# A change to a kernel

A Trainium2 kernel in raw Bass. Each change is traced through the code before it is run; then its result is given, and at the end why.

## The inputs

From the reference program:

~~~python
kernel_name = 'mk_seq_preln_d2_jaxref_r8_e9e58f'
~~~

The reference program's inputs, by name, type and shape:

~~~text
L0_attn_x: float32 [16, 256, 128]
L0_attn_Wq: float32 [128, 128]
L0_attn_bq: float32 [128]
L0_attn_Wk: float32 [128, 128]
L0_attn_bk: float32 [128]
L0_attn_Wv: float32 [128, 128]
L0_attn_bv: float32 [128]
L0_attn_Wg: float32 [128, 128]
L0_attn_bg: float32 [128]
L0_attn_Wo: float32 [128, 128]
L0_attn_bo: float32 [128]
L0_attn_gamma: float32 [128]
L0_attn_beta: float32 [128]
L0_ffn_gate_w: float32 [128, 64]
L0_ffn_gate_b: float32 [64]
L0_ffn_w1: float32 [64, 128, 512]
L0_ffn_b1: float32 [64, 512]
L0_ffn_w2: float32 [64, 512, 128]
L0_ffn_b2: float32 [64, 128]
L1_attn_W_kv_down: float32 [128, 128]
L1_attn_W_k_up: float32 [128, 128]
L1_attn_W_v_up: float32 [128, 128]
L1_attn_W_q: float32 [128, 128]
L1_attn_W_q_rope: float32 [128, 32]
L1_attn_W_k_rope: float32 [128, 32]
L1_attn_W_o: float32 [128, 128]
L1_ffn_Wr: float32 [8, 128]
L1_ffn_W1: float32 [8, 512, 128]
L1_ffn_W2: float32 [8, 128, 256]
~~~

## The kernel

This version passes the check below. Parts that the changes do not touch are left out, as marked.

~~~python
from contextlib import ExitStack
import numpy as np
import concourse.bass as bass
from concourse import mybir
ALU = mybir.AluOpType
ACT = mybir.ActivationFunctionType
AX = mybir.AxisListType
F32 = mybir.dt.float32
BF16 = mybir.dt.bfloat16
U32 = mybir.dt.uint32
U8 = mybir.dt.uint8
P = 128
B, T = 16, 256
NTOK = B * T
NT = NTOK // P
GT = 4
GN = GT * P
NG = NT // GT
GB = GN // T
# ... lines 20 to 29 left out
NH, HD, DR = 16, 8, 32
SCORE_SCALE = float(1.0 / np.sqrt(HD + DR))
ND = NH // 2
RD = 4
KR = 3 * DR
# ... lines 35 to 38 left out
E1, K1, F1 = 8, 2, 256
# ... lines 40 to 51 left out
class Chain:
    def __init__(self, eng, sem, group, n, base=0, first=0):
        self.eng, self.sem, self.base, self.n, self.k = eng, sem, group * n + base, n, first
    def __call__(self, ins):
        self.k += 1
        ins.then_inc(self.sem, 1)
        self.eng.wait_ge(self.sem, self.base + self.k)
    def end(self, last=None):
        last = self.n if last is None else last
        assert self.k == last, (self.k, last)
def after(g, n):
    return not isinstance(g, int) or g >= n
def within(g, n):
    return not isinstance(g, int) or g < n
# ... lines 66 to 87 left out
def build(nc, x, first_w, first_b, w1, b1t, w2, b2, second_w, W1t, W2t, out, const, masks, rope):
    with ExitStack() as ctx:
        def sb(name, shape, dt=F32):
            return ctx.enter_context(nc.sbuf_tensor("sb_" + name, shape, dt))
        def sem(name):
            return ctx.enter_context(nc.semaphore(name))
# ... lines 94 to 98 left out
        pairbank = [ctx.enter_context(nc.psum_tensor(f"banks{i}", [P, 1024], F32)) for i in range(2)]
        bank = [pairbank[i // 2][:, i % 2 * 512:(i % 2 + 1) * 512] for i in range(4)]
        bank += [ctx.enter_context(nc.psum_tensor(f"bank{i}", [P, 512], F32)) for i in range(4, 8)]
        X = sb("X", [P, NT, P])
# ... lines 103 to 106 left out
        ident = cst[:, 0:128]
        iota_e = cst[:, 256:320]
        mask_sb = sb("mask_sb", [P, NL, GT, P // 2], U8)
        tri = sb("tri", [P, P], BF16)
        ones = sb("ones", [P, P], BF16)
# ... lines 112 to 131 left out
        def eb(name, shape, dt=F32):
            return early.enter_context(nc.sbuf_tensor("sb_" + name, shape, dt))
# ... lines 134 to 156 left out
        r0 = eb("r0", [P, GT, K0])
# ... lines 158 to 167 left out
        gT = eb("gT", [P, 2, HC, P])
        b1T = eb("b1T", [P, E0, HC])
# ... lines 170 to 180 stand in the diff
        maskk = sb("maskk", [P, 2, P], BF16)
        gates = sb("gates", [P, NT, K0])
        gsum = sb("gsum", [P, NT])
        gidx = sb("gidx", [P, 2, GT, K0], U32)
# ... lines 185 to 205 stand in the diff
        xgT = sb("xgT", [P, GN])
        lg1 = sb("lg1", [P, GT, E1])
        best1 = sb("best1", [P, GT, 8])
        ix1 = sb("ix1", [P, GT, 8], U32)
        ixa = sb("ixa", [P, NT, K1])
# ... lines 211 to 221 stand in the diff
        ntile = sb("ntile", [P, E1])
        tend = sb("tend", [P, E1])
# ... lines 224 to 261 left out
        s_w2c, s_pre = sem("s_w2c"), sem("s_pre")
        s_gexp, s_gsub = sem("s_gexp"), sem("s_gsub")
        s_gat = [sem("s_gat0"), sem("s_gat1")]
# ... lines 265 to 274 stand in the diff
        s_shift = [sem(f"s_shift{i}") for i in range(RD)]
# ... lines 276 to 282 stand in the diff
        s_sg, s_ac, s_acTp, s_acT, s_ydp, s_yd = (sem(n) for n in "s_sg s_ac s_acTp s_acT s_ydp s_yd".split())
# ... lines 284 to 288 left out
        def stands_alone(eng):
            eng.sem_inc(s_step, 1)
# ... lines 291 to 293 left out
        def _(sp):
            sp.dma_start(X[:, 0:GT, :], x[0:GN, :].rearrange("(t p) d -> p t d", p=P)).then_inc(s_x, 16)
            for dst, src in ((cst[:], const[:, :]), (wa[:], first_w[:, :]), (ba[:], first_b.partition_broadcast(P)),
                             (mask_in[:], masks.rearrange("p (l n) -> p l n", l=NL))):
                sp.dma_start(dst, src).then_inc(s_const, 16)
            sp.dma_start(X[:, GT:NT, :], x[GN:NTOK, :].rearrange("(t p) d -> p t d", p=P)).then_inc(s_xmore, 16)
# ... lines 300 to 305 left out
            for a in range(8):
                sp.dma_start(z1[4 * a:4 * a + 4].rearrange("a p n -> p a n"), zrow[:].unsqueeze(1).broadcast_to([P, 4, 8 * PX])).then_inc(s_zero1, 16)
# ... lines 308 to 311 left out
            def weights(pair, i):
                e = pair * 2
                sp.dma_start(w1r[:, 2 * i:2 * i + 2, :], w1[bass.ds(e, 2)].rearrange("e d h -> d e h")).then_inc(s_w[i], 16)
                sp.dma_start(w2r[:, 2 * i:2 * i + 2].rearrange("p e c d -> p (e c) d"),
                             w2[bass.ds(e, 2)].rearrange("e (c p) d -> p (e c) d", p=P)).then_inc(s_w[i], 16)
            def slots(pair, q):
                sp.dma_start(xs[:, q, :], slots_in[bass.ds(pair * P, P), :]).then_inc(s_xs[q], 16)
            def store(pair, q):
                sp.wait_ge(s_ys, pair + 1)
                sp.dma_start(slots_out[bass.ds(pair * P, P), :], ys[:, q, :]).then_inc(s_yo[q], 16)
# ... lines 322 to 324 left out
            for p in range(2):
                sp.wait_ge(s_scat[p], 16 * GT * K0 * (NG // 2))
# ... lines 327 to 345 left out
            for dst, src in ((wc[:], second_w[:, :]), (rope_sb[:], rope[:, :])):
                sp.dma_start(dst, src).then_inc(s_w2c, 16)
            sp.wait_ge(s_pre, 1)
            for r in range(2):
                sp.dma_start(SK[KM + r:KM + r + 1].bitcast(F32), onerow[:]).then_inc(s_ones1, 16)
            sp.wait_ge(s_xa, 1)
            sp.dma_start(w1d[:], W1t.rearrange("p (e n) -> p e n", e=E1)).then_inc(s_wd, 16)
            sp.dma_start(w2d[:], W2t.rearrange("p (e c n) -> p e c n", e=E1, c=2)).then_inc(s_wd, 16)
            def write_parts(grp, side):
                g, p = grp.g, grp.par
                sp.wait_ge((s_ql, s_kl)[side], g + 1)
                for r, src in enumerate(((qkh, qkh, qkl), (qkh, qkl, qkh))[side]):
                    sp.dma_start(parts[p, side, r * HD:(r + 1) * HD].rearrange("d h n -> (d h) n"),
                                 src[:, side].bitcast(F32)).then_inc(s_parts, 16)
            def fill(grp, i):
# ... lines 361 to 373 stand in the diff
                sp.wait_ge(s_mT, g * ND + i + 1)
                for h in range(2):
                    sp.dma_start(SQ[KM + h:KM + h + 1, 2 * r:2 * r + 2, :].bitcast(F32), mT[8 * h:8 * h + 8, i % 2, :]
# ... lines 377 to 386 left out
            for p in range(2):
                sp.wait_ge(s_scat1[p], 16 * GT * K1 * (NG // 2))
            sp.wait_ge(s_zero1, 16 * 8)
            sp.wait_ge(s_tiles, 1)
            def tile_in(t, q):
                row = sp.value_load(tli[0:1, 1, bass.ds(t, 1)], min_val=0, max_val=E1 * REG - P)
                sp.dma_start(xd[:, q, :], rows1_in[bass.ds(row, P), :]).then_inc(s_xs[q], 16)
# ... lines 394 to 415 left out
            def result(g):
                sp.wait_ge(s_fin, g + 1)
                sp.dma_start(out_t[:, bass.ds(g * GT, GT), :], X[:, bass.ds(g * GT, GT), :]).then_inc(s_out, 16)
# ... lines 419 to 426 left out
            sp.wait_ge(s_out, 16 * NG)
        @block.gpsimd
        def _(pool):
# ... lines 430 to 435 left out
            def residuals(grp):
# ... lines 437 to 440 left out
                pool.tensor_tensor(xb[:, grp.par], xn[:, grp.par], bo_b.unsqueeze(1).broadcast_to([P, GT, P]),
                                   ALU.add).then_inc(s_xnb, 1)
                xt = X[:, bass.ds(g * GT, GT), :]
                pool.tensor_tensor(xt, xt, beta_b.unsqueeze(1).broadcast_to([P, GT, P]), ALU.add).then_inc(s_xnb, 1)
# ... lines 445 to 458 left out
            def gather0(grp):
                if after(grp.g, 2):
                    pool.wait_ge(s_radd, grp.g - 1)
                pool.tensor_copy(gidx[:, grp.par, :, 0:K0], gslot[:, bass.ds(grp.g * GT, GT), :]).then_inc(s_gidx, 1)
# ... lines 463 to 474 left out
            def scatter1(grp):
                g, p = grp.g, grp.par
                pool.wait_ge(s_row1, g + 1)
                for k in range(K1):
                    if k:
                        pool.wait_ge(s_scat1[p], 16 * GT * (K1 * grp.half + k))
                    stands_alone(pool)
                    pool.tensor_copy(xg[:, p, :, P], places[:, k, bass.ds(g * GT, GT)]).then_inc(s_place, 1)
                    pool.wait_ge(s_place, K1 * g + k + 1)
# ... lines 484 to 501 left out
        def _(act):
            act.wait_ge(s_const, 16 * NCONST)
            def norm_in(grp):
                act.wait_ge(s_xnTp, grp.g + 1)
                act.activation(xnT[:], bank[0][:], ACT.Copy).then_inc(s_xnT, 1)
# ... lines 507 to 515 left out
            def cross(grp):
                act.wait_ge(s_cross, grp.g + 1)
                act.activation(AXT[:], bank[4][:, 0:GB * P].rearrange("p (b n) -> p b n", b=GB), ACT.Copy).then_inc(s_axt, 1)
            def attended(grp):
                act.wait_ge(s_av, grp.g + 1)
                act.activation(OT[:], bank[5][:], ACT.Copy).then_inc(s_ot, 1)
            def router_in0(grp):
                act.wait_ge(s_xfTp, grp.g + 1)
                act.activation(xfT[:], bank[7][:], ACT.Copy).then_inc(s_xfT, 1)
# ... lines 525 to 530 left out
            with act.Fori(1, NPAIR // 2) as j:
                for p in range(2):
# ... lines 533 to 544 stand in the diff
                act.wait_ge((s_q1p, s_kp)[side], grp.g + 1)
                act.activation(qkh[:, side], bank[2][:], ACT.Copy).then_inc((s_qh, s_kh)[side], 1)
            def values_in(grp):
                act.wait_ge(s_v1p, grp.g + 1)
                act.activation(V1[:, grp.par, :, :, 0:HD], bank[2][:].rearrange("p (t h d) -> p t h d", t=GT, h=NH), ACT.Copy).then_inc(s_v1, 1)
            def shift_rows(grp, i):
                act.wait_ge(s_mTp, grp.g * ND + i + 1)
                if after(grp.g, 1) or i >= 2:
                    r = (i - 2) % RD
                    act.wait_ge(s_shift[r], 64 * grp.g + (32 * (1 + (i - 2) // RD) if i >= 2 else 0))
                act.activation(mT[:, i % 2, :], bank[7][0:16, 0:P], ACT.Copy).then_inc(s_mT, 1)
# ... lines 556 to 558 left out
            def raw_out(grp, i):
                act.wait_ge(s_pv, grp.g * (ND // 2) + i // 2 + 1)
                act.activation(raw[:], bank[6][:], ACT.Copy).then_inc(s_raw, 1)
            def attended_in(grp):
                act.wait_ge(s_attTp, grp.g + 1)
                act.activation(attT[:], bank[3][:], ACT.Copy).then_inc(s_attT, 1)
            def router_in(grp):
                act.wait_ge(s_xgTp, grp.g + 1)
                act.activation(xgT[:], bank[3][:], ACT.Copy).then_inc(s_xgT, 1)
            def some(i, lo, hi):
                def stage(grp):
                    for n in range(lo, hi):
                        exponentials(grp, i, n)
# ... lines 572 to 579 stand in the diff
                slots_of += [some(i, 0, 2)]
                if i % 2 == 0:
                    slots_of.append(((lambda k: lambda grp: raw_out(grp, k))((i - 1) % ND), 2 if i else 3))
                slots_of += [(shifts(k), lag), some(i, 2, 4)] + more.get(i, [])
# ... lines 584 to 586 left out
            def d_in(t, p):
                act.wait_ge(s_xsTp, NPAIR + t + 1)
                act.activation(xdT[:, p], bank[p][:, 0:P], ACT.Copy).then_inc(s_xsT, 1)
# ... lines 590 to 592 left out
            def d_out(t, p, q, wait):
# ... lines 594 to 596 left out
                act.activation(yd[:, q], bank[6 + p][:, 0:P], ACT.Copy).then_inc(s_yd, 1)
# ... lines 598 to 615 left out
        def _(dve):
# ... lines 617 to 625 left out
            dve.memset(ones[:], 1.0).then_inc(s_tri, 1)
            dve.wait_ge(s_tri, 2)
            def variance(i, link, src):
# ... lines 629 to 636 left out
                dve.tensor_scalar(ve[:, i, :], mv[:, i, :, 1], EPS, None, ALU.add).then_inc(s_ve[i], 1)
# ... lines 638 to 652 left out
            def norm(grp):
# ... lines 654 to 657 left out
                normalize(0, grp, X[:, bass.ds(g * GT, GT), :], xn[:, p]).then_inc(s_xn, 1)
            def values(grp):
# ... lines 660 to 663 left out
                dve.tensor_tensor(V[:, p], bank[3][:].rearrange("p (t n) -> p t n", t=GT),
                                  bv_b.unsqueeze(1).broadcast_to([P, GT, P]), ALU.add).then_inc(s_ve_, 1)
            def diagonal(grp):
# ... lines 667 to 670 left out
                dve.tensor_tensor(q, q, gg, ALU.mult).then_inc(s_upd, 1)
                if after(g, 2):
                    dve.wait_ge(s_av, g - 1)
                dve.tensor_tensor(AD[:, p].rearrange("p (t n) -> p t n", t=GT), bank[6][:].rearrange("p (t n) -> p t n", t=GT),
                                  ident.unsqueeze(1).broadcast_to([P, GT, P]), ALU.mult).then_inc(s_aev, 1)
                dve.wait_ge(s_aev, g * NLP + 1)
            def level(grp, lo, hi):
# ... lines 678 to 680 left out
                for lv in range(lo, hi):
# ... lines 682 to 684 left out
                    if m < 64:
# ... lines 686 to 688 left out
                        dve.tensor_tensor(blocks(k, m)[:, :, 0], blocks(k, m)[:, :, 0],
                                          t3[:, :, 1:2].broadcast_to([P, GN // m // 2, m]), ALU.mult).then_inc(s_upd, 1)
# ... lines 691 to 723 left out
            def post_c(grp):
# ... lines 725 to 727 left out
                normalize(2, grp, X[:, bass.ds(g * GT, GT), :], xf[:, p]).then_inc(s_xf, 1)
# ... lines 729 to 754 left out
            def place(grp):
# ... lines 756 to 762 left out
                dve.sem_inc(s_posr, 1)
# ... lines 764 to 772 left out
                dve.sem_inc(s_slot, 1)
# ... lines 774 to 784 left out
            def turn(pair, i):
                p = i % 2
                dve.wait_ge(s_hTp, pair + 1)
                dve.tensor_tensor(hT[:, p].rearrange("p c (e s) -> p c e s", e=2),
                                  bank[3 + p][:].rearrange("p (c e s) -> p c e s", c=HC, e=2),
                                  b1T[:, bass.ds(2 * pair, 2), :].rearrange("p e c -> p c e").unsqueeze(3).broadcast_to([P, HC, 2, CAP]),
                                  ALU.add).then_inc(s_hT, 1)
            def outputs(pair, i, lap):
# ... lines 793 to 796 left out
                dve.tensor_tensor(ys[:, q], bank[5 + i % 2][:, 0:P],
                                  b2_b[:, bass.ds(pair, 1)].rearrange("p o d -> p (o d)"), ALU.add).then_inc(s_ys, 1)
# ... lines 799 to 821 left out
            dve.memset(ones8[:], 1.0)
# ... lines 823 to 830 stand in the diff
                last = dve.tensor_scalar(maskk[:, h], Y[:, 0], -MASKED, MASKED, ALU.mult, ALU.add)
            link(last)
            link(dve.memset(V1[:, :, :, :, HD:HD + 1], 1.0))
            dve.sem_inc(s_pre, 1)
            link(dve.tensor_tensor(gates[:], top0[:], top0[:, :, 0:1].broadcast_to([P, NT, K0]), ALU.subtract))
            dve.sem_inc(s_gsub, 1)
            dve.wait_ge(s_gexp, 1)
            link(dve.tensor_reduce(gsum[:], gates[:], AX.X, ALU.add))
            link(dve.reciprocal(gsum[:], gsum[:]))
            link(dve.tensor_tensor(gates[:], gates[:], gsum[:].unsqueeze(2).broadcast_to([P, NT, K0]), ALU.mult))
# ... lines 841 to 846 stand in the diff
                dve.wait_ge(s_gat[p], 16 * GT * K0 * (grp.half + 1))
                for k in range(lo, hi):
                    for t in range(GT):
                        xt = X[:, bass.ds(g * GT + t, 1), :].rearrange("p o d -> p (o d)")
# ... lines 851 to 853 left out
                if hi == K0:
                    dve.sem_inc(s_radd, 1)
                link.end(hi)
            def combined_stats(grp):
                link = Chain(dve, c_C, grp.g, 5, first=3)
                variance(3, link, X[:, bass.ds(grp.g * GT, GT), :])
                link.end()
            def combined_norm(grp):
# ... lines 862 to 890 stand in the diff
            def maxima(grp, i, h):
# ... lines 892 to 922 stand in the diff
                link = Chain(dve, c_R, g, 3)
                dve.wait_ge(s_wo1, g + 1)
                xt = X[:, bass.ds(g * GT, GT), :]
                link(dve.tensor_tensor(xt, xt, bank[3][:].rearrange("p (t n) -> p t n", t=GT), ALU.add))
                dve.sem_inc(s_x3, 1)
                variance(4, link, xt)
                link.end()
            def output_norm(grp):
                g, p = grp.g, grp.par
                if after(g, 2):
                    dve.wait_ge(s_scat1[p], 16 * GT * K1 * grp.half)
# ... lines 934 to 940 stand in the diff
                for t in range(GT):
                    last = dve.max(best1[:, t, :], lg1[:, t, :])
                link(last)
                dve.tensor_copy(gt1[:, bass.ds(g * GT, GT), :], best1[:, :, 0:K1])
                for t in range(GT):
                    last = dve.max_index(ix1[:, t, :], best1[:, t, :], lg1[:, t, :])
# ... lines 947 to 970 stand in the diff
                dve.sem_inc(s_row1, 1)
                link.end()
# ... lines 973 to 976 left out
            def side(stage, which):
# ... lines 978 to 986 stand in the diff
                k, lag = next_duo(i, 2)
# ... lines 988 to 994 left out
            dve.sem_inc(s_gsub, 1)
            dve.wait_ge(s_tot, 1)
# ... lines 997 to 1010 left out
            dve.sem_inc(s_tiles, 1)
# ... lines 1012 to 1015 left out
            dve.sem_inc(s_tiles, 1)
            link.end()
            def d_act(t, p):
                dve.wait_ge(s_sg, t + 1)
                dve.tensor_tensor(ac[:, p], bank[2 + p][:, 0:F1], sg[:, p], ALU.mult).then_inc(s_ac, 1)
# ... lines 1021 to 1060 left out
        def _(pe):
# ... lines 1062 to 1141 left out
            def earlier0(grp):
# ... lines 1143 to 1146 left out
                for t in range(GT):
                    dst = bank[7][:, 256 + t * E0:256 + (t + 1) * E0]
# ... lines 1149 to 1158 left out
            def tokens_in(pair, i, lap):
                p, q = i % 2, i % NQ
                pe.wait_ge(s_xs[q], 16 * (lap * (PAIRS // NQ) + i // NQ + 1))
                pe.transpose(bank[7 * p][:, 0:P], xs[:, q, :], ident).then_inc(s_xsTp, 1)
# ... lines 1163 to 1204 left out
                pairs(lap)
            pairs(NROUND - 1, last_lap=True)
# ... lines 1207 to 1212 stand in the diff
                if after(g, 1):
                    pe.wait_ge(s_v1, g)
# ... lines 1215 to 1246 stand in the diff
                    bk = bank[b]
                    keys = SK[0:KM, 2 * r + h, :].rearrange("p (b c n) -> p b c n", b=GB, c=2)[:, b, ::-1, :]
# ... lines 1249 to 1253 left out
                                     skip_group_check=True)
                last.then_inc(s_max, 1)
# ... lines 1256 to 1262 stand in the diff
                    pe.wait_ge(s_norm, 2 * turned_pairs(g, i))
                pe.transpose(bank[7][0:16, 0:P], ms[:, i % 2, :].bitcast(F32), ident).then_inc(s_mTp, 1)
            def scores(grp, i, n):
                g, r = grp.g, i % RD
# ... lines 1267 to 1270 left out
                if n == 0:
                    pe.wait_ge(s_shift[r], 64 * g + (32 if i < RD else 64))
# ... lines 1273 to 1279 left out
            def values(grp, i):
                g, p = grp.g, grp.par
                pe.wait_ge(s_exp, (g * ND + i + 1) * 4)
                if i == 0:
                    pe.wait_ge(s_v1, g + 1)
# ... lines 1285 to 1297 left out
            def turn_values(grp, m):
# ... lines 1299 to 1301 left out
                pe.wait_ge(s_mT, g * ND + (2 * m + 4 if m < 3 or within(g, NG - 1) else ND))
# ... lines 1303 to 1309 stand in the diff
                pe.wait_ge(s_norm, 2 * (g + 1) * (ND // 2))
                if after(g, 1):
                    pe.wait_ge(s_row1, g)
                for t in range(GT):
                    last = pe.transpose(bank[3][:, t * P:(t + 1) * P], att[:, t, :], ident)
                last.then_inc(s_attTp, 1)
# ... lines 1316 to 1327 stand in the diff
            def logits1(grp):
                pe.wait_ge(s_xgT, grp.g + 1)
                for t in range(GT):
                    last = pe.matmul(bank[3][:, t * E1:(t + 1) * E1], xgT[:, t * P:(t + 1) * P], wr_sb[:], start=True, stop=True)
                last.then_inc(s_lg1, 1)
            def earlier1(grp):
                g = grp.g
# ... lines 1335 to 1347 stand in the diff
                        scores(grp, i, n)
                return stage, 2
# ... lines 1350 to 1356 stand in the diff
                slots_of += [some_scores(i, 0, 2), ((lambda k: lambda grp: values(grp, k))((i - 1) % ND), 2 if i else 3),
                             on(i, 1, turn_maxima), on(i, 2, max_scores, 0), some_scores(i, 2, 4)]
                if i % 2 == 0:
                    slots_of.append(((lambda m: lambda grp: turn_values(grp, m))((i // 2 - 1) % (ND // 2)), 2 if i else 3))
# ... lines 1361 to 1367 stand in the diff
                p = q % 2
                pe.wait_ge(s_xs[q], 16 * (NPAIR // NQ + lap + 1))
                pe.transpose(bank[p][:, 0:P], xd[:, q, 0:P], ident).then_inc(s_xsTp, 1)
# ... lines 1371 to 1411 left out
def constants():
# ... lines 1413 to 1421 left out
    for level, m in enumerate(LEVELS):
        j = np.arange(P)[:, None]
        i = np.array([i for i in range(P) if i // m % 2 == 1])[None]
        masks[:, level] = (j // m % 2 == 0) & (i // m == j // m + 1)
# ... lines 1426 to 1432 stand in the diff
        return w.reshape(P, NH, HD).transpose(0, 2, 1).reshape(P, NH * HD)
    def swapped(w):
        return np.concatenate([w[:, DR // 2:], w[:, :DR // 2]], 1)
# ... lines 1436 to 1438 left out
    out["first_b"] = np.concatenate([a["L0_attn_" + n] for n in ("bv", "bo", "gamma", "beta")] + [a["L0_ffn_gate_b"]])
    for n in ("w1", "w2", "b2"):
# ... lines 1441 to 1448 stand in the diff
    return {n: np.ascontiguousarray(v) for n, v in out.items()}
# ... lines 1450 to 1459 left out
~~~

## The check

Each version is built for the chip and then run in the instruction-level simulator with its race detector on. The run must end, and the outputs must be finite and agree with the reference within bounds. A version can fail by a data race, a semaphore race, a deadlock, NaN or inf, wrong values, a read of memory that it has not written, or a refusal by the build. The simulator fills memory that was never written with NaN and refuses most reads of bytes that still belong to an earlier tile. The race detector takes semaphore waits and drains, with what follows from them, as order. Queue order serves between TensorE's matmuls and transposes, except in the row-tile case below; on another engine it does not order a compute instruction's write after an earlier compute instruction's read, whatever the distance. It also counts as data races, when nothing orders them, two engines on one PSUM bank and 32-partition quadrant, reads included; two matmuls from different row tiles of one tiling mode into one bank and quadrant; and two Pool instructions in which different Q7 cores both read or both write the same 16 partitions, the cores being counted from each operand's start partition. A wait on an engine's compute instruction covers its earlier compute instructions. Most reads of SBUF or PSUM bytes last written under another tensor's name are refused, padding included.

## Change 1, to the kernel above

~~~diff
--- before.py
+++ after.py
@@ -170,11 +170,15 @@
         b2_b = eb("b2_b", [P, NPAIR, P])
         ys = eb("ys", [P, NQ, P])
         early.close()
-        wc = sb("wc", [P, 5 * P + 4 * DR + E1])
-        wkvd_sb, wku_sb, wvu_sb, wq1_sb, wo1_sb = (wc[:, i * P:(i + 1) * P] for i in range(5))
-        wqr_sb, wkr_sb = (wc[:, 5 * P + 2 * DR * i:5 * P + 2 * DR * (i + 1)] for i in range(2))
-        wr_sb = wc[:, 5 * P + 4 * DR:]
-        rope_sb = sb("rope", [2 * DR, T])
+        wc = sb("wc", [P, 6 * P + 4 * DR + E1])
+        wkvd_sb, wq1_sb, wo1_sb, half_sum = (wc[:, i * P:(i + 1) * P] for i in range(4))
+        wup_sb = wc[:, 4 * P:6 * P + 2 * DR]
+        wqr_sb = wc[:, 6 * P + 2 * DR:6 * P + 4 * DR]
+        wr_sb = wc[:, 6 * P + 4 * DR:]
+        wkvdT = sb("wkvdT", [P, P])
+        wf = sb("wf", [P, 2 * P + 4 * DR])
+        wk_sb1, wv_sb1, wrope_sb = (wf[:, i * P:(i + 1) * P] for i in range(3))
+        rope_sb = sb("rope", [P, T])
         identb = sb("identb", [P, P], BF16)
         ones8 = sb("ones8", [P, E1])
         maskq = sb("maskq", [P, 2, P], BF16)
@@ -185,21 +189,21 @@
         R = sb("R", [P, 2, GT * K0, P])
         xa = sb("xa", [P, GT, P])
         xaT = sb("xaT", [P, GN])
-        ckvT = sb("ckvT", [P, GN])
         qkh = sb("qkh", [P, 2, GN], F32R)
         qkl = sb("qkl", [P, 2, GN], F32R)
-        rt = sb("rt", [DR, 2, GN])
-        rp = sb("rp", [KR, 2, GN], F32R)
+        rt = sb("rt", [P, GN])
+        rh = sb("rh", [P, GN], F32R)
+        rl = sb("rl", [P, GN], F32R)
         SQ = sb("SQ", [P, 2 * RD, GN], F32R)
         SK = sb("SK", [P, 2 * RD, GN], F32R)
         V1 = sb("V1", [P, 2, GT, NH, 32])
-        mx = sb("mx", [P, 2, 2, GB, 2])
+        mx = sb("mx", [P, 2, 2, GB, 3])
         ms = sb("ms", [P, 2, 2 * 8], F32R)
         mT = sb("mT", [2 * 8, 2, P])
         onerow = sb("onerow", [2 * RD, GN])
         PT = sb("PT", [P, 2, 4, 384])
         raw = sb("raw", [P, GN])
-        rec = sb("rec", [P, 4, 4])
+        rec = sb("rec", [P, 2, 4, GB])
         att = sb("att", [P, GT, P])
         attT = sb("attT", [P, GN])
         xg = sb("xg", [P, 2, GT, PX])
@@ -211,11 +215,10 @@
         posa = sb("posa", [P, NT, K1])
         oh1 = sb("oh1", [P, GT, K1, E1])
         ohp1 = sb("ohp1", [P, GT, K1, E1])
-        M1 = sb("M1", [P, GT, E1])
-        M1b = sb("M1b", [P, GT, E1], BF16)
-        gcnt1 = sb("gcnt1", [P, E1])
-        count1 = sb("count1", [P, E1])
-        count1b = sb("count1b", [P, E1], BF16)
+        M1 = sb("M1", [P, E1, GT + 1])
+        M1b = sb("M1b", [P, E1, GT], BF16)
+        before1 = sb("before1", [P, E1, GT + 1], BF16)
+        within1 = sb("within1", [P, E1, GT + 1])
         srow1 = sb("srow1", [P, 2, GT, K1], U32)
         w1d = sb("w1d", [P, E1, 2 * F1])
         w2d = sb("w2d", [P, E1, 2, P])
@@ -265,10 +268,10 @@
         s_radd, s_gidx = sem("s_radd"), sem("s_gidx")
         s_ve += [sem("s_ve3"), sem("s_ve4")]
         s_rs += [sem("s_rs3"), sem("s_rs4")]
-        (s_xa, s_xaTp, s_xaT, s_ckvp, s_ckv, s_q1p, s_qh, s_ql, s_qr, s_rq, s_kp, s_kh, s_kl, s_v1p, s_v1, s_kr, s_rk,
+        (s_xa, s_xaTp, s_xaT, s_foldp, s_fold, s_q1p, s_qh, s_ql, s_ropep, s_rt, s_kp, s_kh, s_kl, s_v1p, s_v1, s_rot, s_rh, s_rl,
          s_parts, s_max, s_maxr, s_ms, s_mTp, s_mT, s_st, s_exp, s_pv, s_raw, s_rawTp, s_norm,
          s_attTp, s_attT, s_wo1, s_x3, s_xg, s_xgTp, s_xgT, s_lg1, s_M1, s_pos1, s_row1) = (
-            sem(n) for n in ("s_xa s_xaTp s_xaT s_ckvp s_ckv s_q1p s_qh s_ql s_qr s_rq s_kp s_kh s_kl s_v1p s_v1 s_kr s_rk "
+            sem(n) for n in ("s_xa s_xaTp s_xaT s_foldp s_fold s_q1p s_qh s_ql s_ropep s_rt s_kp s_kh s_kl s_v1p s_v1 s_rot s_rh s_rl "
                              "s_parts s_max s_maxr s_ms s_mTp s_mT s_st s_exp s_pv s_raw s_rawTp s_norm "
                              "s_attTp s_attT s_wo1 s_x3 s_xg s_xgTp s_xgT s_lg1 s_M1 s_pos1 s_row1").split())
         s_fill = [sem(f"s_fill{i}") for i in range(RD)]
@@ -276,7 +279,7 @@
         s_scat1 = [sem("s_scat1_0"), sem("s_scat1_1")]
         s_put = s_scat + s_scat1
         put_from = [16 * GT * K0 * (NG // 2)] * 2 + [16 * GT * K1 * (NG // 2)] * 2
-        c_C, c_N, c_R, c_T, c_Q = (sem(n) for n in ("c_C", "c_N", "c_R", "c_T", "c_Q"))
+        c_C, c_R, c_T, c_Q = (sem(n) for n in ("c_C", "c_R", "c_T", "c_Q"))
         s_fin1 = sem("s_fin1")
         s_tot, s_tiles = sem("s_tot"), sem("s_tiles")
         s_wd, s_xmore, s_place, s_dest = (sem(n) for n in ("s_wd", "s_xmore", "s_place", "s_dest"))
@@ -361,13 +364,15 @@
                 g, p, r = grp.g, grp.par, i % RD
                 if i == 0:
                     sp.wait_ge(s_parts, 96 * (g + 1))
-                    sp.wait_ge(s_rk, g + 1)
+                    sp.wait_ge(s_rl, g + 1)
                 if after(g, 1) or i >= RD:
                     sp.wait_ge(s_st, 4 * (g * ND + i - RD + 1))
+                if i < RD:
+                    for S, r0, n, src in ((SQ, 0, 2 * DR, rh[0:2 * DR]), (SQ, 2 * DR, DR, rl[0:DR]),
+                                          (SK, 0, DR, rl[2 * DR:3 * DR]), (SK, DR, 2 * DR, rh[2 * DR:4 * DR])):
+                        sp.dma_start(S[r0:r0 + n, 2 * r:2 * r + 2, :].bitcast(F32), src.bitcast(F32).unsqueeze(1).broadcast_to([n, 2, GN])
+                                     ).then_inc(s_fill[r], 16)
                 for side, S in ((0, SQ), (1, SK)):
-                    if i < RD:
-                        sp.dma_start(S[0:KR, 2 * r:2 * r + 2, :].bitcast(F32),
-                                     rp[:, side].bitcast(F32).unsqueeze(1).broadcast_to([KR, 2, GN])).then_inc(s_fill[r], 16)
                     sp.dma_start(S[KR:KM, 2 * r:2 * r + 2, :].bitcast(F32), parts[p, side, :, 2 * i:2 * i + 2, :]).then_inc(s_fill[r], 16)
             def shift(grp, i):
                 g, r = grp.g, i % RD
@@ -533,12 +538,20 @@
                     gelus(2 * j + p, p)
             act.wait_ge(s_gsub, 1)
             act.activation(gates[:], gates[:], ACT.Exp).then_inc(s_gexp, 1)
+            act.wait_ge(s_foldp, 1)
+            act.activation(wkvdT[:], bank[2][:, 0:P], ACT.Copy).then_inc(s_fold, 1)
+            act.wait_ge(s_foldp, 2)
+            act.activation(wf[:, 0:2 * P + 2 * DR], bank[3][:, 0:2 * P + 2 * DR], ACT.Copy).then_inc(s_fold, 1)
             def norm1_in(grp):
                 act.wait_ge(s_xaTp, grp.g + 1)
                 act.activation(xaT[:], bank[2][:], ACT.Copy).then_inc(s_xaT, 1)
-            def latent(grp):
-                act.wait_ge(s_ckvp, grp.g + 1)
-                act.activation(ckvT[:], bank[2][:], ACT.Copy).then_inc(s_ckv, 1)
+            def rope_upper(grp):
+                g = grp.g
+                if after(g, 1):
+                    for r in range(RD):
+                        act.wait_ge(s_fill[r], 128 * g - 32)
+                act.wait_ge(s_rot, g + 1)
+                act.activation(rh[:], bank[3][:], ACT.Copy).then_inc(s_rh, 1)
             def upper(grp, side):
                 if after(grp.g, 1):
                     act.wait_ge(s_parts, 96 * grp.g)
@@ -572,8 +585,8 @@
                 return stage, 2
             def shifts(i):
                 return lambda grp: shift_rows(grp, i)
-            more = {0: [(norm1_in, 1), (attended_in, 3)], 1: [(latent, 1)], 2: [(lambda grp: upper(grp, 0), 1)],
-                    3: [(lambda grp: upper(grp, 1), 1)], 4: [(values_in, 1)], 5: [(router_in, 3)]}
+            more = {0: [(norm1_in, 1), (attended_in, 3)], 1: [(lambda grp: upper(grp, 0), 1)],
+                    3: [(lambda grp: upper(grp, 1), 1), (rope_upper, 1)], 4: [(values_in, 1)], 5: [(router_in, 3)]}
             slots_of = []
             for i in range(ND):
                 k, lag = next_duo(i, 1)
@@ -823,8 +836,9 @@
             dve.tensor_copy(identb[:], ident)
             for h in range(2):
                 dve.tensor_scalar(maskq[:, h], cst[:, 128:256], MASKED, None, ALU.mult)
-            dve.memset(count1[:], 0.0)
-            dve.memset(count1b[:], 0.0)
+            dve.memset(M1[:, :, 0:1], 0.0)
+            dve.memset(within1[:, :, 0:1], 0.0)
+            dve.memset(within1[:, :, 1:GT + 1], 1.0)
             dve.memset(V1[:], 0.0)
             link(dve.tensor_tensor(Y[:, 0], cst[:, 128:256], ident, ALU.add))
             for h in range(2):
@@ -841,6 +855,7 @@
             link(dve.tensor_tensor(gates[:], gates[:], valid[:], ALU.mult))
             link.end()
             dve.wait_ge(s_w2c, 32)
+            dve.tensor_copy(wf[:, 2 * P + 2 * DR:], wqr_sb).then_inc(s_fold, 1)
             def combine(grp, lo, hi):
                 g, p = grp.g, grp.par
                 link = Chain(dve, c_C, g, 5, first=lo)
@@ -862,29 +877,13 @@
                 if after(grp.g, 1):
                     dve.wait_ge(s_xaTp, grp.g)
                 normalize(3, grp, X[:, bass.ds(grp.g * GT, GT), :], xa[:]).then_inc(s_xa, 1)
-            def rotate(grp, side):
-                g = grp.g
-                link = Chain(dve, c_N, g, 8, first=4 * side)
-                dve.wait_ge((s_qr, s_kr)[side], g + 1)
-                for h in range(2):
-                    last = dve.tensor_tensor(rt[:, h].rearrange("p (b t) -> p b t", b=GB),
-                                      bank[3][h * DR:(h + 1) * DR, :].rearrange("p (b t) -> p b t", b=GB),
-                                      rope_sb[h * DR:(h + 1) * DR, :].unsqueeze(1).broadcast_to([DR, GB, T]), ALU.mult)
-                link(last)
-            def rotated(grp, side):
-                g = grp.g
-                link = Chain(dve, c_N, g, 8, first=4 * side + 1)
-                if side == 0 and after(g, 1):
-                    for r in range(RD):
-                        dve.wait_ge(s_fill[r], 96 * g - 32)
-                link(dve.tensor_tensor(rt[:, 0], rt[:, 0], rt[:, 1], ALU.add))
-                for r in ((0, 1), (0, 2))[side]:
-                    last = dve.tensor_copy(rp[r * DR:(r + 1) * DR, side], rt[:, 0])
-                link(last)
-                r = (2, 1)[side]
-                link(dve.tensor_tensor(rp[r * DR:(r + 1) * DR, side], rt[:, 0], rp[0:DR, side].bitcast(F32), ALU.subtract))
-                dve.sem_inc((s_rq, s_rk)[side], 1)
-                link.end(4 * side + 4)
+            def rotate(grp):
+                dve.wait_ge(s_ropep, grp.g + 1)
+                dve.tensor_tensor(rt[:].rearrange("p (b t) -> p b t", b=GB), bank[3][:].rearrange("p (b t) -> p b t", b=GB),
+                                  rope_sb[:].unsqueeze(1).broadcast_to([P, GB, T]), ALU.mult).then_inc(s_rt, 1)
+            def rope_lower(grp):
+                dve.wait_ge(s_rh, grp.g + 1)
+                dve.tensor_tensor(rl[:], bank[3][:], rh[:].bitcast(F32), ALU.subtract).then_inc(s_rl, 1)
             def lower(grp, side):
                 dve.wait_ge((s_qh, s_kh)[side], grp.g + 1)
                 dve.tensor_tensor(qkl[:, side], bank[2][:], qkh[:, side].bitcast(F32), ALU.subtract).then_inc((s_ql, s_kl)[side], 1)
@@ -892,31 +891,30 @@
                 u = grp.g * ND + i
                 m = mx[:, i % 2]
                 dve.wait_ge(s_max, u * 2 + h + 1)
-                for c, lo, hi in ((0, P, 2 * P), (1, 2 * P, 4 * P)):
-                    last = dve.tensor_reduce(m[:, h, :, c], pairbank[0][:].rearrange("p (b n) -> p b n", b=GB)[:, :, lo:hi], AX.X, ALU.max)
-                last.then_inc(s_maxr, 1)
+                dve.tensor_reduce(m[:, h], pairbank[0][:].rearrange("p (b c n) -> p b c n", b=GB, c=4)[:, :, 1:4, :], AX.X, ALU.max
+                                  ).then_inc(s_maxr, 1)
                 if h == 1:
                     dve.wait_ge(s_maxr, u * 2 + 2)
-                    mm = m.rearrange("p h b c -> p (h b c)")
-                    dve.tensor_scalar(ms[:, i % 2, 0:8], mm, -1.0, None, ALU.mult).then_inc(s_ms, 1)
-                    dve.wait_ge(s_ms, 2 * u + 1)
-                    dve.scalar_tensor_tensor(ms[:, i % 2, 8:16], mm, -1.0, ms[:, i % 2, 0:8].bitcast(F32), ALU.mult, ALU.subtract).then_inc(s_ms, 1)
+                    mm = m.rearrange("p h b c -> p (h b) c")
+                    upper, lower = (ms[:, i % 2, 8 * j:8 * j + 8].rearrange("p (a c) -> p a c", c=2) for j in range(2))
+                    dve.tensor_tensor(mm[:, :, 1], mm[:, :, 1], mm[:, :, 2], ALU.max).then_inc(s_ms, 1)
+                    dve.wait_ge(s_ms, 3 * u + 1)
+                    dve.tensor_scalar(upper, mm[:, :, 0:2], -1.0, None, ALU.mult).then_inc(s_ms, 1)
+                    dve.wait_ge(s_ms, 3 * u + 2)
+                    dve.scalar_tensor_tensor(lower, mm[:, :, 0:2], -1.0, upper.bitcast(F32), ALU.mult, ALU.subtract).then_inc(s_ms, 1)
             def divide(grp, m):
                 g = grp.g
                 n = g * (ND // 2) + m
                 dve.wait_ge(s_rawTp, n + 1)
                 if m == 0 and after(g, 1):
                     dve.wait_ge(s_attTp, g)
-                v5 = bank[7][:].rearrange("p (u c h b d) -> p u c h b d", u=2, c=2, h=2, b=2)
-                dve.reciprocal(rec[:], bank[7][:].rearrange("p (u j d) -> p u j d", u=4, j=4)[:, :, :, HD]).then_inc(s_norm, 1)
+                v4 = bank[7][:].rearrange("p (c j b d) -> p c j b d", c=2, j=4, b=GB)
+                dve.reciprocal(rec[:].rearrange("p c j b -> p (c j b)"), bank[7][:].rearrange("p (a d) -> p a d", d=32)[:, :, HD]).then_inc(s_norm, 1)
                 dve.wait_ge(s_norm, 2 * n + 1)
-                r5 = rec[:].rearrange("p (u c) (h b) -> p u c h b", u=2, h=2)
                 for c in range(2):
-                    for b in range(2):
-                        h0 = 4 * m * HD
-                        last = dve.tensor_tensor(
-                            att[:, 2 * b + c, h0:h0 + 4 * HD].rearrange("p (u h d) -> p u h d", u=2, h=2),
-                            v5[:, :, c, :, b, 0:HD], r5[:, :, c, :, b].unsqueeze(3).broadcast_to([P, 2, 2, HD]), ALU.mult)
+                    last = dve.tensor_tensor(
+                        att[:, c::2, 4 * m * HD:4 * (m + 1) * HD].rearrange("p b (j d) -> p j b d", j=4),
+                        v4[:, c, :, :, 0:HD], rec[:, c].unsqueeze(3).broadcast_to([P, 4, GB, HD]), ALU.mult)
                 last.then_inc(s_norm, 1)
             def output_stats(grp):
                 g = grp.g
@@ -934,7 +932,7 @@
                 normalize(4, grp, X[:, bass.ds(g * GT, GT), :], xg[:, p, :, 0:P]).then_inc(s_xg, 1)
             def choose1(grp):
                 g, p = grp.g, grp.par
-                link = Chain(dve, c_Q, g, 11)
+                link = Chain(dve, c_Q, g, 9)
                 dve.wait_ge(s_lg1, g + 1)
                 link(dve.tensor_copy(lg1[:], bank[3][:, 0:GT * E1].rearrange("p (t e) -> p t e", t=GT)))
                 stands_alone(dve)
@@ -947,24 +945,24 @@
                 link(last)
                 ixg, posg = ixa[:, bass.ds(g * GT, GT), :], posa[:, bass.ds(g * GT, GT), :]
                 link(dve.tensor_copy(ixg, ix1[:, :, 0:K1]))
-                for t in range(GT):
-                    last = dve.tensor_tensor(oh1[:, t], iota_e[:, 0:E1].unsqueeze(1).broadcast_to([P, K1, E1]),
-                                         ixa[:, bass.ds(g * GT + t, 1), :].rearrange("p o k -> p (o k)").unsqueeze(2).broadcast_to([P, K1, E1]), ALU.is_equal)
-                link(last)
-                dve.tensor_tensor(M1b[:], oh1[:, :, 0], oh1[:, :, 1], ALU.add).then_inc(s_M1, 1)
-                link(dve.tensor_reduce(gcnt1[:], oh1[:].rearrange("p t k e -> p e (t k)"), AX.X, ALU.add))
-                link.end(6)
+                link(dve.tensor_tensor(oh1[:].rearrange("p t k e -> p (t k) e"), iota_e[:, 0:E1].unsqueeze(1).broadcast_to([P, GT * K1, E1]),
+                                       ixg.rearrange("p t k -> p (t k)").unsqueeze(2).broadcast_to([P, GT * K1, E1]), ALU.is_equal))
+                oh_e = oh1[:].rearrange("p t k e -> p k e t")
+                dve.tensor_tensor(M1b[:], oh_e[:, 0], oh_e[:, 1], ALU.add)
+                link(dve.tensor_tensor(M1[:, :, 1:GT + 1], oh_e[:, 0], oh_e[:, 1], ALU.add))
+                link(dve.tensor_tensor_scan(before1[:].rearrange("p e t -> p (e t)"), within1[:].rearrange("p e t -> p (e t)"),
+                                            M1[:].rearrange("p e t -> p (e t)"), 0.0, ALU.mult, ALU.add))
+                dve.sem_inc(s_M1, 1)
+                link.end(7)
             def place1(grp):
                 g, p = grp.g, grp.par
-                link = Chain(dve, c_Q, g, 11, first=6)
+                link = Chain(dve, c_Q, g, 9, first=7)
                 ixg, posg = ixa[:, bass.ds(g * GT, GT), :], posa[:, bass.ds(g * GT, GT), :]
                 dve.wait_ge(s_pos1, g + 1)
-                for t in range(GT):
-                    last = dve.tensor_tensor(ohp1[:, t], oh1[:, t], bank[3][:, 256 + t * E1:256 + (t + 1) * E1].unsqueeze(1).broadcast_to([P, K1, E1]), ALU.mult)
-                link(last)
-                link(dve.tensor_tensor(count1[:], count1[:], gcnt1[:], ALU.add))
-                link(dve.tensor_copy(count1b[:], count1[:]))
-                link(dve.tensor_reduce(posg, ohp1[:], AX.X, ALU.add))
+                dve.tensor_copy(M1[:, :, 0], before1[:, :, GT])
+                link(dve.tensor_tensor(ohp1[:], oh1[:], bank[3][:, 256:256 + GT * E1].rearrange("p (e t) -> p t e", t=GT).unsqueeze(2)
+                                       .broadcast_to([P, GT, K1, E1]), ALU.mult))
+                dve.tensor_reduce(posg, ohp1[:], AX.X, ALU.add)
                 if after(g, 2):
                     dve.wait_ge(s_scat1[p], 16 * GT * K1 * grp.half)
                 link(dve.scalar_tensor_tensor(srow1[:, p], ixg, float(REG), posg, ALU.mult, ALU.add))
@@ -978,9 +976,8 @@
                 return lambda grp: stage(grp, which), 1
             def choices(lo, hi):
                 return lambda grp: combine(grp, lo, hi), 0
-            before = {3: [side(rotated, 0)], 4: [side(rotated, 1)], 5: [choices(0, 1)], 6: [choices(2, 3)],
-                      7: [(combined_stats, 0)]}
-            behind = {1: [(output_stats, 3)], 2: [side(lower, 0), side(rotate, 0)], 3: [side(lower, 1), side(rotate, 1)],
+            before = {4: [(rope_lower, 1)], 5: [choices(0, 1)], 6: [choices(2, 3)], 7: [(combined_stats, 0)]}
+            behind = {1: [(output_stats, 3)], 2: [side(lower, 0), (rotate, 1)], 3: [side(lower, 1)],
                       4: [(output_norm, 3)], 5: [choices(1, 2)], 6: [(choose1, 3)], 7: [(place1, 3), (combined_norm, 0)]}
             slots_of = []
             for i in range(ND):
@@ -1207,6 +1204,10 @@
             pe.wait_ge(s_w2c, 32)
             pe.wait_ge(s_pre, 1)
             pe.wait_ge(s_ones1, 32)
+            pe.transpose(bank[2][:, 0:P], wkvd_sb, ident).then_inc(s_foldp, 1)
+            pe.wait_ge(s_fold, 1)
+            pe.matmul(bank[3][:, 0:2 * P + 2 * DR], wkvdT[:], wup_sb, start=True, stop=True).then_inc(s_foldp, 1)
+            pe.wait_ge(s_fold, 3)
             def norm1_in(grp):
                 g = grp.g
                 pe.wait_ge(s_xa, g + 1)
@@ -1215,32 +1216,30 @@
                 for t in range(GT):
                     last = pe.transpose(bank[2][:, t * P:(t + 1) * P], xa[:, t, :], ident)
                 last.then_inc(s_xaTp, 1)
-            def latent(grp):
+            def own_q(grp):
                 pe.wait_ge(s_xaT, grp.g + 1)
-                pe.matmul(bank[2][:], wkvd_sb[:], xaT[:], start=True, stop=True).then_inc(s_ckvp, 1)
-            def own_q(grp):
+                pe.matmul(bank[2][:], wq1_sb, xaT[:], start=True, stop=True).then_inc(s_q1p, 1)
+            def rope_in(grp):
                 g = grp.g
-                pe.wait_ge(s_ckv, g + 1)
-                pe.matmul(bank[2][:], wq1_sb[:], xaT[:], start=True, stop=True).then_inc(s_q1p, 1)
                 if after(g, 2):
                     pe.wait_ge(s_x3, g - 1)
-                pe.matmul(bank[3][0:2 * DR, :], wqr_sb[:], xaT[:], start=True, stop=True).then_inc(s_qr, 1)
+                pe.matmul(bank[3][:], wrope_sb, xaT[:], start=True, stop=True).then_inc(s_ropep, 1)
             def own_k(grp):
-                g = grp.g
-                pe.wait_ge(s_ql, g + 1)
-                pe.matmul(bank[2][:], wku_sb[:], ckvT[:], start=True, stop=True).then_inc(s_kp, 1)
-                pe.wait_ge(c_N, 8 * g + 1)
-                pe.matmul(bank[3][0:2 * DR, :], wkr_sb[:], ckvT[:], start=True, stop=True).then_inc(s_kr, 1)
+                pe.wait_ge(s_ql, grp.g + 1)
+                pe.matmul(bank[2][:], wk_sb1, xaT[:], start=True, stop=True).then_inc(s_kp, 1)
+            def rope_sum(grp):
+                pe.wait_ge(s_rt, grp.g + 1)
+                pe.matmul(bank[3][:], half_sum, rt[:], start=True, stop=True).then_inc(s_rot, 1)
             def own_v(grp):
                 pe.wait_ge(s_kl, grp.g + 1)
                 for t in range(GT):
-                    last = pe.matmul(bank[2][:, t * P:(t + 1) * P], ckvT[:, t * P:(t + 1) * P], wvu_sb[:], start=True, stop=True)
+                    last = pe.matmul(bank[2][:, t * P:(t + 1) * P], xaT[:, t * P:(t + 1) * P], wv_sb1, start=True, stop=True)
                 last.then_inc(s_v1p, 1)
             def max_scores(grp, i, h):
                 g, r = grp.g, i % RD
                 u = g * ND + i
                 if h == 0:
-                    pe.wait_ge(s_fill[r], 96 * g + (64 if i < RD else 96))
+                    pe.wait_ge(s_fill[r], 128 * g + (96 if i < RD else 128))
                 if h or i or after(g, 1):
                     pe.wait_ge(s_maxr, 2 * u + h)
                 for b in range(GB):
@@ -1256,7 +1255,7 @@
             def turn_maxima(grp, i):
                 g = grp.g
                 u = g * ND + i
-                pe.wait_ge(s_ms, 2 * u + 2)
+                pe.wait_ge(s_ms, 3 * u + 3)
                 if i or after(g, 1):
                     pe.wait_ge(s_mT, u)
                 if i >= 4 or after(g, 1):
@@ -1303,7 +1302,8 @@
                 if m or after(g, 1):
                     pe.wait_ge(s_norm, 2 * n)
                 for c in range(4):
-                    last = pe.transpose(bank[7][:, c * P:(c + 1) * P], raw[:, c * P:(c + 1) * P], ident)
+                    at = (c % 2 * 2 + c // 2) * P
+                    last = pe.transpose(bank[7][:, at:at + P], raw[:, c * P:(c + 1) * P], ident)
                 last.then_inc(s_rawTp, 1)
             def attended_in(grp):
                 g = grp.g
@@ -1316,12 +1316,12 @@
             def output1(grp):
                 pe.wait_ge(s_attT, grp.g + 1)
                 for t in range(GT):
-                    last = pe.matmul(bank[3][:, t * P:(t + 1) * P], attT[:, t * P:(t + 1) * P], wo1_sb[:], start=True, stop=True)
+                    last = pe.matmul(bank[3][:, t * P:(t + 1) * P], attT[:, t * P:(t + 1) * P], wo1_sb, start=True, stop=True)
                 last.then_inc(s_wo1, 1)
             def router_in(grp):
                 g, p = grp.g, grp.par
                 pe.wait_ge(s_xg, g + 1)
-                pe.wait_ge(s_rk, g + 3 if within(g, NG - 2) else NG)
+                pe.wait_ge(s_rl, g + 3 if within(g, NG - 2) else NG)
                 for t in range(GT):
                     last = pe.transpose(bank[3][:, t * P:(t + 1) * P], xg[:, p, t, 0:P], ident)
                 last.then_inc(s_xgTp, 1)
@@ -1335,13 +1335,9 @@
                 pe.wait_ge(s_M1, g + 1)
                 if after(g, 1):
                     pe.wait_ge(s_row1, g)
-                for t in range(GT):
-                    dst = bank[3][:, 256 + t * E1:256 + (t + 1) * E1]
-                    pe.matmul(dst, tri[:], M1b[:, t], start=True, stop=False)
-                    for u in range(t):
-                        pe.matmul(dst, ones[:], M1b[:, u], start=False, stop=False)
-                    last = pe.matmul(dst, ones[:], count1b[:], start=False, stop=True)
-                last.then_inc(s_pos1, 1)
+                dst = bank[3][:, 256:256 + GT * E1]
+                pe.matmul(dst, tri[:], M1b[:].rearrange("p e t -> p (e t)"), start=True, stop=False)
+                pe.matmul(dst, ones[:], before1[:, :, 0:GT], start=False, stop=True).then_inc(s_pos1, 1)
             def some_scores(i, lo, hi):
                 def stage(grp):
                     for n in range(lo, hi):
@@ -1350,7 +1346,7 @@
             def on(i, n, stage, *args):
                 k, lag = next_duo(i, n)
                 return lambda grp: stage(grp, k, *args), lag
-            more = {0: [(norm1_in, 1), (attended_in, 3)], 1: [(latent, 1), (output1, 3)], 2: [(own_q, 1)], 3: [(own_k, 1)],
+            more = {0: [(norm1_in, 1), (attended_in, 3)], 1: [(own_q, 1), (output1, 3)], 2: [(rope_in, 1)], 3: [(own_k, 1), (rope_sum, 1)],
                     4: [(own_v, 1)], 5: [(router_in, 3)], 6: [(logits1, 3)], 7: [(earlier1, 3)]}
             slots_of = []
             for i in range(ND):
@@ -1361,7 +1357,7 @@
                 slots_of += more[i] + [on(i, 2, max_scores, 1)]
             steps(pe, slots_of)
             pe.wait_ge(s_row1, NG)
-            pe.matmul(bank[0][:, 0:E1], ones[:], count1b[:], start=True, stop=True).then_inc(s_tot, 1)
+            pe.matmul(bank[0][:, 0:E1], ones[:], before1[:, :, GT], start=True, stop=True).then_inc(s_tot, 1)
             pe.wait_ge(s_wd, 32)
             pe.wait_ge(s_tiles, 1)
             def d_in(t, q, lap):
@@ -1426,7 +1422,7 @@
     inv = (1.0 / 10000.0 ** (np.arange(0, DR, 2, dtype=np.float32) / np.float32(DR))).astype(np.float32)
     angle = np.outer(np.arange(T, dtype=np.float32), inv).astype(np.float32)
     cos, sin = np.cos(angle).T, np.sin(angle).T
-    rope = np.ascontiguousarray(np.concatenate([cos, cos, -sin, sin], 0).astype(np.float32))
+    rope = np.ascontiguousarray(np.concatenate([cos, cos, -sin, sin] * 2, 0).astype(np.float32))
     return {"const": cst, "masks": masks.reshape(P, -1), "rope": rope}
 def layout(a):
     def by_dim(w):
@@ -1441,8 +1437,9 @@
         out[n] = a["L0_ffn_" + n]
     out["b1t"] = a["L0_ffn_b1"].reshape(E0, HC, P).transpose(2, 0, 1).reshape(P, E0 * HC)
     qr, kr = a["L1_attn_W_q_rope"], a["L1_attn_W_k_rope"]
-    out["second_w"] = np.concatenate([a["L1_attn_W_kv_down"], by_dim(a["L1_attn_W_k_up"]), a["L1_attn_W_v_up"],
-                                      by_dim(a["L1_attn_W_q"]), a["L1_attn_W_o"], qr, swapped(qr), kr, swapped(kr),
+    half_sum = np.kron(np.array([[0, 0, 1, 1], [0, 0, 1, 1], [1, 1, 0, 0], [1, 1, 0, 0]]), np.eye(DR)).astype(np.float32)
+    out["second_w"] = np.concatenate([a["L1_attn_W_kv_down"], by_dim(a["L1_attn_W_q"]), a["L1_attn_W_o"], half_sum,
+                                      by_dim(a["L1_attn_W_k_up"]), a["L1_attn_W_v_up"], kr, swapped(kr), qr, swapped(qr),
                                       a["L1_ffn_Wr"].T], 1)
     out["W1t"] = a["L1_ffn_W1"].transpose(2, 0, 1).reshape(P, E1 * 2 * F1)
     out["W2t"] = a["L1_ffn_W2"].reshape(E1, P, 2, F1 // 2).transpose(3, 0, 2, 1).reshape(P, E1 * F1)
~~~

### Trace

1. The hunks, in diff order.
 - Weights: `wc` is re-cut (kv_down, q, o, `half_sum`, `wup_sb`, `wqr_sb`, `wr_sb`). `wkvdT` and `wf` are new; `rope_sb` grows to 128 rows.
 - Tiles: `ckvT` and `rp` leave, `rh` and `rl` arrive, and `rt`, `mx`, `rec`, `M1`, `M1b` are reshaped. `before1` and `within1` replace the counts.
 - Semaphores: `s_foldp`, `s_fold`, `s_ropep`, `s_rt`, `s_rot`, `s_rh`, `s_rl` are new; `c_N` goes.
 - SP `fill`: four rope DMAs per early duo plus two for parts.
 - ACT: two fold copies from banks 2 and 3, then `rope_upper`.
 - DVE: memsets, a copy into `wf`, `rotate`, `rope_lower`, and rewritten `maxima`, `divide`, `choose1`, `place1`.
 - PE: fold transpose and matmul, rope matmuls, new fill and `s_ms` counts, permuted raw transposes, two position matmuls.
 - Host: `rope` doubled, `second_w` reordered.

2. Widths of the weights. `wup_sb` is 4P to 6P+2DR = 512 to 832, 320 columns. The host order after `half_sum` is k_up (128), v_up (128), kr (32), swapped kr (32): 320. `wqr_sb` is 832 to 896 and `wr_sb` is the last 8. `wf` has 384 columns: the fold fills 0:320 and the DVE copy fills 320:384. The fold matmul has N=320, within one bank. `wkvdT` as lhsT gives kv_down @ ups, which is the folded weight.

3. Rope algebra. `wrope_sb` gives output blocks k, swapped k, q, swapped q, each 32 rows, and `rope` is cos, cos, -sin, sin twice, matching 64 rows per side. In `half_sum`, output blocks 0 and 1 add input blocks 2 and 3 (q), and output blocks 2 and 3 add blocks 0 and 1 (k). SQ then receives q-high, q-high, q-low; SK receives k-low, k-high, k-high. The products are hi·lo, hi·hi, lo·hi, as before.

4. `s_fill` counts. For r=0 in one group: i=0 posts 4+2 DMAs = 96, i=4 posts 2 = 32, in total 128. PE waits 128g+96 and 128g+128. ACT's reuse wait 128g-32 equals 128(g-1)+96, so all `rh` reads of the previous group have landed. These agree.

5. `maxima` and `divide`. `s_ms` is raised three times per duo; the waits are 3u+1, 3u+2, 3u+3. The reduction over `[:, :, 1:4, :]` gives three maxima per b, and entries 1 and 2 are merged, reproducing the ranges P:2P and 2P:4P. In `divide`, source chunk c = 2b+parity lands at slot parity·2+b; with four 32-wide items per slot, (j, b) then covers two slots of four, j=0..3 with b inside. This is consistent with the old (u, h) items provided that the raw layout is unchanged.

6. The fold handshake. PE, after `s_w2c`, `s_pre`, `s_ones1`:
 `pe.transpose(bank[2][:, 0:P], wkvd_sb, ident).then_inc(s_foldp, 1)`
 `pe.wait_ge(s_fold, 1)`
 `pe.matmul(..., wkvdT[:], wup_sb, ...)`.
 ACT: `act.wait_ge(s_foldp, 1)`, then the copy into `wkvdT` with `.then_inc(s_fold, 1)`.
 DVE: `dve.wait_ge(s_w2c, 32)`, then `dve.tensor_copy(wf[:, 2 * P + 2 * DR:], wqr_sb).then_inc(s_fold, 1)`.
 Does anything hold DVE's increment back until ACT's first one? DVE has waited on `s_gexp` >= 1, which ACT raises before its `s_foldp` wait. It then runs four chained gate operations and waits for `s_w2c`. None of these names `s_foldp` or `s_fold`. ACT's copy depends on the PE transpose, which depends on `s_ones1`, two DMAs issued after `s_pre`. The Trainium skill's DMA page puts about 2 µs of fixed time on a DMA, so DVE's increment can well be first.
 With DVE first, `s_fold` is 1 when PE arrives; the wait passes and the matmul reads `wkvdT` before ACT has written it. With ACT first, the wait passes rightly. Two unordered increments can meet `pe.wait_ge(s_fold, 1)`. The later `pe.wait_ge(s_fold, 3)` takes all three and is sound, but it stands after the matmul. This is a fault, and a semaphore race by construction.

7. Old contents of banks 2 and 3 at the fold. `s_pre` comes after chained DVE work at the end of the pair phase, whose outputs depend on that phase's ACT work. Bank 3 is written after that too. The gelu is in lines left out.

8. `choose1` chain. Links: lg1 copy 1, max 2, max_index 3, ixa 4, oh1 5, M1 6, scan 7; `end(7)` holds. The scan restarts at each e because `within1[:, e, 0]` is 0, taking the carry in `M1[:, e, 0]`. Then `before1[e, t]` is the carry plus tiles below t. Per-partition counts stay at most 64, exact in bf16. `M1b` is unlinked, but its next link covers it.

9. `place1` chain, first=7: ohp1 gives 8 and srow1 gives 9, so `end` holds. Yet `dve.tensor_reduce(posg, ohp1[:], AX.X, ALU.add)` has lost its link, and the next instruction reads `posg`: `dve.scalar_tensor_tensor(srow1[:, p], ixg, float(REG), posg, ...)`. Does a wait sit between? Only `s_scat1[p]` for g>=2, which concerns earlier scatters. The Trainium skill's VectorE page says the DRAIN does not make a same-engine read-after-write safe. This is a second fault, a data race on `posa`, met in every group, but after the fold in program time.

10. `before1` reuse. PE reads it in `earlier1`; DVE waits `s_pos1` >= g+1 in `place1` before the next group's scan. The final `before1[:, :, GT]` matmul follows `s_row1` >= NG. Both are ordered.

11. Ranking. The two faults are the ambiguous `s_fold` wait and the unguarded `posg` read. The first is met during set-up of the second layer, before any group. It breaks the rule that a wait be met by definite increments, whichever engine is quicker. Its consequence, an unordered or unwritten read of `wkvdT`, would be a data race or an unwritten read if reported under another heading. A semaphore race at `s_fold` is forecast as the first failure, with the `posg` data race behind it.

Verdict before the run: it fails with a semaphore race (chance of passing: 3 in 100).

### Result

The version failed with a data race.

~~~text
RaceCondition: Single-core race (core 0)
WRITE(sb_wkvdT) without proper synchronization with prior op READ(sb_wkvdT) which is PE instruction #1098, but this WRITE is only synchronized with PE instructions through #1097.
Prior Instruction I-8483 :  PE Matmult wait:S[s_fold]>=1 out=[dt.float32@banks1_set+512:[[1024, 128], [1, 320]]] in=[dt.float32@sb_wc_set+512:[[904, 128], [1, 320]], dt.float32@sb_wkvdT_set:[[128, 128], [1, 128]]] start_tensor_calc=True stop_tensor_calc=True tile_size=(128, 128) tile_position=(0, 0)  update:S[s_foldp]++1
Current Instruction I-2183 : ACT Activation wait:S[s_foldp]>=1 out=[dt.float32@sb_wkvdT_set:[[128, 128], [1, 128]]] in=[dt.float32@banks1_set:[[1024, 128], [1, 128]], 0, 1, 0] func=ActivationFunctionType.Copy  update:S[s_fold]++1
~~~

## Trying a fix

Step 6 found this: PE #1098, the fold matmul, read `sb_wkvdT` before ACT's I-2183 wrote it, its `s_fold` >= 1 met by DVE. DVE's increment must follow ACT's first. Step 9's unlinked `posg` reduction needs its link back, making ten links.

~~~diff
--- before.py
+++ after.py
@@ -856,4 +856,5 @@
             link.end()
             dve.wait_ge(s_w2c, 32)
+            dve.wait_ge(s_fold, 1)
             dve.tensor_copy(wf[:, 2 * P + 2 * DR:], wqr_sb).then_inc(s_fold, 1)
             def combine(grp, lo, hi):
@@ -933,5 +934,5 @@
             def choose1(grp):
                 g, p = grp.g, grp.par
-                link = Chain(dve, c_Q, g, 9)
+                link = Chain(dve, c_Q, g, 10)
                 dve.wait_ge(s_lg1, g + 1)
                 link(dve.tensor_copy(lg1[:], bank[3][:, 0:GT * E1].rearrange("p (t e) -> p t e", t=GT)))
@@ -957,5 +958,5 @@
             def place1(grp):
                 g, p = grp.g, grp.par
-                link = Chain(dve, c_Q, g, 9, first=7)
+                link = Chain(dve, c_Q, g, 10, first=7)
                 ixg, posg = ixa[:, bass.ds(g * GT, GT), :], posa[:, bass.ds(g * GT, GT), :]
                 dve.wait_ge(s_pos1, g + 1)
@@ -963,5 +964,5 @@
                 link(dve.tensor_tensor(ohp1[:], oh1[:], bank[3][:, 256:256 + GT * E1].rearrange("p (e t) -> p t e", t=GT).unsqueeze(2)
                                        .broadcast_to([P, GT, K1, E1]), ALU.mult))
-                dve.tensor_reduce(posg, ohp1[:], AX.X, ALU.add)
+                link(dve.tensor_reduce(posg, ohp1[:], AX.X, ALU.add))
                 if after(g, 2):
                     dve.wait_ge(s_scat1[p], 16 * GT * K1 * grp.half)
~~~

DVE can raise `s_fold` only after ACT has written `wkvdT`, so PE's first wait has one meaning and its wait for 3 still takes all increments. No cycle arises: ACT's first copy needs only `s_pre` and `s_gsub`, both raised by DVE earlier. In `place1` the links run 8, 9, 10 and the base moves with them. The remaining risk is a hidden fault in the new bank 3 rope stages or a left-out use of `c_Q`. Chance of passing: 85 in 100.

The patched version passed the check.

The run confirms that the patched set passes; the version was not run on a chip. The added wait cures the race and gives up overlap: DVE's `wf` copy and `combine` now follow ACT's `wkvdT` copy. A separate semaphore for DVE's copy, which PE also awaits, would do. The forecast's "needs only `s_pre` and `s_gsub`" is false: PE's transpose also waits for `s_w2c` and `s_ones1`; neither closes a cycle. No run tested the `posg` link alone.

## Why change 1 failed

The deciding rule is that a count identifies a producer only if no other producer's increment can meet it first; it follows from the code, and the message confirms the missing order. Before the change there was no fold, and `place1` linked its reduction.

A chip could be harmed when DVE's increment comes first: engines run in parallel and synchronize only through semaphores, so the matmul could fold stale bytes into the K, V and key rope weights. The size of the error was not run.

The trace in hindsight. Step 6 found the cause and the schedule, but ended "a semaphore race by construction", and step 11 ranked that heading first. Neither asked which report that schedule gives. Once PE is released early, the matmul's read and ACT's write of one buffer have no order, which is visible in the printed lines. Step 11 even named the data race, as a secondary heading. Why the detector gave no semaphore report first is not shown.

Step 9's second fault was not reached by the failing run. The VectorE page supports it as a real hazard. The patched version does not have it: with the reduction linked, three links after `first=7` reach 10.

Step 5 writes the chunk index as 2b+parity, but the old view `(u c h b d)` makes its high part u, with b inside the chunk; j is then 2u+h, and the step's conclusion still holds.

To carry over. When a set-up step shares one semaphore between two producing engines, check each intermediate wait for which increment can meet it first. If the wrong one can, follow the released reader to the buffer it touches, since the report may be a data race there.
